# A change to a kernel

A Trainium2 kernel in raw Bass. Each change is traced through the code before it is run; then its result is given, and at the end why.

## The inputs

From the reference program:

~~~python
kernel_name = 'mk_gnn_resnorm_d4_gnn_r32_a93b61'
~~~

The reference program's inputs, by name, type and shape:

~~~text
x: float32 [3125, 256]
src: int32 [50000]
dst: int32 [50000]
edge_attr_50: float32 [50000, 50]
edge_type_2: int32 [50000]
edge_weight: float32 [50000]
L1_gnn_query: float32 [64, 256]
L1_gnn_gate_w1: float32 [512, 256]
L1_gnn_gate_b1: float32 [256]
L1_gnn_gate_w2: float32 [256, 256]
L1_gnn_gate_b2: float32 [256]
L1_gnn_W1: float32 [2, 768, 512]
L1_gnn_q1: float32 [512, 4]
L1_gnn_k1: float32 [512, 4]
L1_gnn_b1: float32 [512]
L1_gnn_W2: float32 [2, 512, 512]
L1_gnn_q2: float32 [512, 4]
L1_gnn_k2: float32 [512, 4]
L1_gnn_b2: float32 [512]
L1_gnn_W3: float32 [2, 512, 128]
L1_gnn_q3: float32 [128, 1]
L1_gnn_k3: float32 [128, 1]
L1_gnn_b3: float32 [128]
L1_gnn_proj_w: float32 [128, 256]
L1_gnn_proj_b: float32 [256]
L2_gnn_aw_W: float32 [256, 256]
L2_gnn_aw_b: float32 [256]
L2_gnn_m1_W: float32 [50, 256]
L2_gnn_m1_b: float32 [256]
L2_gnn_m2_W: float32 [256, 256]
L2_gnn_m2_b: float32 [256]
L2_gnn_o1_W: float32 [256, 256]
L2_gnn_o1_b: float32 [256]
L2_gnn_o2_W: float32 [256, 256]
L2_gnn_o2_b: float32 [256]
L3_gnn_W: float32 [256, 256]
L3_gnn_b: float32 [256]
~~~

## The kernel

This version passes the check below. Parts that the changes do not touch are left out, as marked.

~~~python
from contextlib import ExitStack
import numpy as np
import concourse.bass as bass
from concourse import mybir
F32 = mybir.dt.float32
I32 = mybir.dt.int32
ALU = mybir.AluOpType
ACT = mybir.ActivationFunctionType
AX = mybir.AxisListType
N, E, D = 3125, 50000, 256
P = 125
NT, ET = N // P, E // P
EC = 100
NEC = ET // EC
# ... lines 15 to 18 left out
G = 4
NG = NCH // G
STAGES = NG + 2
NCOL = (STAGES + 2) * G
LV = 6
U = 16
HF = 4
Q4 = U // HF
STEPS = ET + NT - 1
KS = -(-STEPS // U) * U
NODE_SHIFT = 0.5 / P - 0.5
T = 12
NS = KS // T
H4 = 4 * T
MW = 4 * P + 1
TWO_PI_HI, TWO_PI_LO = 6.28125, 0.0019353071795864769
# ... lines 35 to 40 stand in the diff
    for lv in range(LV):
        b = t // (1 << lv)
        masks[:, lv] = ((b[:, None] + 1 == b[None, :]) & (b[None, :] % 2 == 1))[:, None, :]
    ident = np.eye(128, dtype=np.float32)
    masks[:, LV] = ident[:, None, :]
    iota = np.broadcast_to(np.arange(512, dtype=np.float32), (128, 512))
# ... lines 47 to 52 left out
    return dict(c_masks=masks, c_heads=heads, c_ident=ident, c_iota=np.ascontiguousarray(iota), c_column=column, c_tri=tri,
                c_low=np.ascontiguousarray(tri.T))
class Mem:
# ... lines 56 to 64 left out
    def sb(self, name, shape, dt=F32):
        return self.ctx.enter_context(self.nc.sbuf_tensor(f"{self.phase}_{name}_sb", shape, dt))
    def ps(self, name, shape=(128, 512)):
        return self.ctx.enter_context(self.nc.psum_tensor(f"{self.phase}_{name}_ps", list(shape), F32))
    def sem(self, name):
        self.sems.append(self.nc.alloc_semaphore(f"{self.phase}_{name}"))
        return self.sems[-1]
EP, EF = 125, 400
SUBS = 4
WIN = 8
NF = 4
BATCH, NBATCH = 25, 5
SPLIT = 13
def layer0_list(nc, mem, dr, col, turns):
# ... lines 79 to 85 left out
    carry, fresh, rank, place, chunk = (mem.sb(n, [EP, EF]) for n in ("carry", "fresh", "rank", "place", "chunk"))
    planes = mem.sb("planes", [EP, 6, EF])
    offset, total, first = mem.sb("offset", [EP, 1]), mem.sb("total", [EP, 1]), mem.sb("first", [EP, 1])
# ... lines 89 to 93 left out
    NTB = BATCH * SUBS
# ... lines 95 to 108 left out
    vec = nc.vector
    half_rows = (SPLIT, BATCH - SPLIT)
    def pick_tiles(b):
        at = b * NTB
# ... lines 113 to 320 left out
    masks = mem.sb("masks", [128, LV + 1, G, 128])
# ... lines 322 to 344 left out
    vec = nc.vector
# ... lines 346 to 357 left out
            def load(group, q):
                rows = dr["rho"].rearrange("c r -> (c r)")[bass.ds(group * (G * R), G * R)]
                sp.dma_start(rb[q][:].rearrange("p g r -> p (g r)"), rows.partition_broadcast(128)).then_inc(
                    (sems["rb_in0"], sems["rb_in1"])[q], 16)
# ... lines 362 to 571 left out
    shape = [EC, NEC, P]
# ... lines 573 to 576 left out
    k["etile"] = mem.sb("k_etile", [1, KS + U], I32)
# ... lines 578 to 581 left out
    k["place"], k["value"] = mem.sb("k_place", [P, ET], I32), mem.sb("k_value", [P, ET, 2], I32)
    k["bucket"] = mem.sb("k_bucket", [1, KS], I32)
    k["q_row"] = mem.sb("k_q_row", [P, NT], I32)
    k["first"] = mem.sb("k_first", [EC, NEC], I32)
# ... lines 586 to 589 left out
    shape = [EC, NEC, P]
# ... lines 591 to 598 left out
    f = {n: mem.sb("f_" + n, shape) for n in ints}
# ... lines 600 to 617 left out
    landed, floats, counted, placed = (mem.sem("o_" + n) for n in ("landed", "floats", "counted", "placed"))
    stored, back, turned, copied = (mem.sem("o_" + n) for n in ("stored", "back", "turned", "copied"))
    member, summed, taken, cosine = (mem.sem("o_" + n) for n in ("member", "summed", "taken", "cosine"))
    local, ends_made, dl_turned, dl_copied, masked, mask_out = (mem.sem("o_" + n) for n in (
        "local", "ends_made", "dl_turned", "dl_copied", "masked", "mask_out"))
    vec = nc.vector
# ... lines 624 to 663 left out
            vec.memset(keep["etile"][:], 0)
# ... lines 665 to 669 left out
            vec.tensor_copy(keep["first"][:], f["dst"][:, :, 0])
# ... lines 671 to 763 left out
                    vec.tensor_copy(keep["etile"][0:1, 0:KS], ps[0:1, :]).then_inc(taken, 1)
# ... lines 765 to 873 left out
    return dict(pr=projection_buffers(mem, 6, 512, 4), gw1=mem.sb("gw1", [128, 4, D]), gw2=mem.sb("gw2", [128, 2, D]),
                gb1=mem.sb("gb1", [128, 2]), gb2=mem.sb("gb2", [128, 2]), gc=mem.sb("gc", [128, 2]),
                qc=mem.sb("qc", [128, 2]), qb=mem.sb("qb", [128, 2, P]), xb=mem.sb("xb", [P, 2, 512]),
                kb=mem.sb("kb", [P, 2, 8]))
def source_order(nc, mem, dr, keep, gate):
    src, tile, lane = mem.sb("src", [P, ET]), mem.sb("tile", [P, ET]), mem.sb("lane", [P, ET])
    hot, running = mem.sb("hot", [P, NT, ET]), mem.sb("running", [P, NT, ET])
    before, count, base = mem.sb("before", [P, NT]), mem.sb("count", [P, NT]), mem.sb("base", [P, NT])
    place, step = mem.sb("place", [P, ET]), mem.sb("step", [P, ET])
# ... lines 883 to 887 left out
    landed, blanked, cleared, counted, totals, spread, started, passed, listed = (mem.sem(n) for n in (
        "landed", "blanked", "cleared", "counted", "totals", "spread", "begun", "passed", "listed"))
# ... lines 890 to 892 left out
    vec, mm, pr = nc.vector, nc.tensor.matmul, gate["pr"]
# ... lines 894 to 1014 left out
            vec.scalar_tensor_tensor(keep["place"][:], place[:], float(KS), step[:], ALU.mult, ALU.add)
# ... lines 1016 to 1025 left out
def put_queries(nc, qe, keep, t, qsb, sem):
    nc.gpsimd.indirect_dma_start(
        out=qe, out_offset=bass.IndirectOffsetOnAxis(ap=keep["q_row"][:, t:t + 1], axis=0),
        in_=qsb[:, t].rearrange("p r h -> p (r h)"), in_offset=None).then_inc(sem, 16)
def node_tiles(nc, keep, first, count):
    _, tiles = nc.values_load_multi_w_load_instructions(keep["nk"][0:1, bass.ds(first, count)], engines=(mybir.EngineType.DVE,),
                                                        min_val=0, max_val=NT - 1)
    return tiles
def part_tiles(nc, keep, s, engine):
    parts = T // HF
# ... lines 1036 to 1048 stand in the diff
    first = mem.sb("first", [EC, NEC, 2, H])
    flat = agg[0:EC].rearrange("p t f -> p (t f)")
# ... lines 1051 to 1054 left out
    mk = mem.sb("mk", [HT, 3, MW])
    sel = mem.sb("sel", [P, 1, T // HF, HF, P])
# ... lines 1057 to 1059 left out
    hot = mem.sb("hot", [H4, 8 + T])
# ... lines 1061 to 1074 left out
    (landed, held, first_in, edge_in, spread, q_summed, q_taken, blank, cleared) = (nm(n) for n in (
        "landed", "held", "first_in", "edge_in", "spread", "q_summed", "q_taken", "blank", "cleared"))
    cut_made, cut_out = nm("cut_made"), [nm(f"cut_out{p}") for p in range(T // HF)]
    x_in, m_in = [nm(f"x{q}") for q in range(3)], [nm(f"m{q}") for q in range(3)]
    (scored, score_turned, ends_made, ends_listed, carried, carry_turned, ready, exped, grown_made, weights_turned,
     weights_made, mask_used, parted, acted, summed, added) = (nm(n) for n in (
         "scored", "score_turned", "ends_made", "ends_listed", "carried", "carry_turned", "ready", "exped", "grown_made",
# ... lines 1082 to 1087 stand in the diff
            for c in range(NEC):
                nc.gpsimd.indirect_dma_start(
                    out=first[:, c].rearrange("p r h -> p (r h)"), out_offset=None, in_=q_table,
                    in_offset=bass.IndirectOffsetOnAxis(ap=keep["first"][:, c:c + 1], axis=0)).then_inc(first_in, 16)
            for step in range(STEPS):
                q, j = step // T % 3, step % T
                if step >= 3 * T and step % HF == 0:
                    pool.wait_ge(summed, step - 2 * T + HF)
                nc.gpsimd.indirect_dma_start(
                    out=gx[:, q, j, :], out_offset=None, in_=table, in_offset=bass.IndirectOffsetOnAxis(
                        ap=keep["row_step"][:, step:step + 1], axis=0)).then_inc(x_in[q], 16)
        @block.sync
        def _(sp):
# ... lines 1101 to 1105 left out
            sp.dma_start(hot[:], dr["c_heads"]).then_inc(landed, 16)
            for q in range(3):
                sp.dma_start(mk[:, q, :], dr["masks"][q, 0:HT, :]).then_inc(m_in[q], 16)
# ... lines 1109 to 1131 stand in the diff
        def _(act):
            def weights(s):
                act.wait_ge(ready, s + 1)
                nc.scalar.activation(wexp[:], dw[:], ACT.Exp).then_inc(exped, 1)
            def scale(s, q):
                act.wait_ge(weights_made, s + 1)
                for j in range(T):
                    for h in range(H - 1 if j < shared * HF else H):
# ... lines 1140 to 1145 stand in the diff
                nc.scalar.copy(qs[:, :, h], psw[h % 2][0:P, 0:KS]).then_inc(q_taken, 1)
# ... lines 1147 to 1160 stand in the diff
                pe.wait_ge(scored, s + 1)
                pe.nop().then_inc(held, 1)
                nc.tensor.transpose(pst[0:HT, 0:P], al[:].rearrange("p h t -> p (h t)"), ident[0:P, 0:P]).then_inc(
# ... lines 1164 to 1185 left out
            def sums(s, q, p, together):
                n = s * T + p * HF
                for j in range(HF):
# ... lines 1189 to 1196 left out
                    for half in range(banks):
                        at = p * HF + j
# ... lines 1199 to 1203 left out
            pe.nop().then_inc(summed, T)
# ... lines 1205 to 1214 left out
            turn_scores(0)
            list_ends(0)
# ... lines 1217 to 1229 stand in the diff
                            list_ends(s + 1)
                        elif p == 1:
                            turn_carry(s + 1)
                        else:
# ... lines 1234 to 1244 stand in the diff
            vec.memset(ones[:], 1.0)
# ... lines 1246 to 1253 stand in the diff
            for c in range(NEC):
                vec.tensor_copy(qedge[c][:, 0], first[:, c])
# ... lines 1256 to 1342 left out
            def add(n, b, tile, steps):
                dve.wait_ge(summed, n + steps + T)
                here = agg[:, bass.ds(tile, 1), 0:F].rearrange("p o (b f) -> p (o b) f", b=banks)
                vec.tensor_tensor(here, psa[b][0:P, :, 0:BF], here, ALU.add).then_inc(added, steps)
                dve.drain()
            def grow_and_add(n, tile, steps):
                dve.wait_ge(summed, n + steps + T)
                here = agg[:, bass.ds(tile, 1), 0:F].rearrange("p o f -> p (o f)")
                for h in range(H):
                    at, inside = h * (W + 1), h % (H // banks) * (W + 1)
# ... lines 1353 to 1356 left out
            def add_part(s, p, firsts):
                n = s * T + p * HF
                with dve.If(firsts[p] < NT):
                    if p:
# ... lines 1361 to 1374 stand in the diff
                hot_nodes(s, 1)
                firsts = last_head(s, q, 1, loads=True)
                add_part(s, 0, firsts)
                if ahead:
                    spread_over_tiles(s + 1)
                hot_nodes(s, 2)
                last_head(s, q, 2)
# ... lines 1382 to 1387 stand in the diff
                    grow(s + 1)
                    hot_nodes(s + 1, 0)
                add_part(s, 2, firsts)
                if ahead:
                    take_weights(s + 1, nxt)
                    last_head(s + 1, nxt, 0)
# ... lines 1394 to 1399 left out
            hot_nodes(0, 0)
# ... lines 1401 to 1411 stand in the diff
    return dict(stats=mem.sb("stats", [P, 6]), mv=mem.sb("mv", [P, 2]), var=mem.sb("var", [P, 1]),
# ... lines 1413 to 1415 left out
    vec = nc.vector
# ... lines 1417 to 1426 left out
    vec = nc.vector
# ... lines 1428 to 1433 left out
    return dict(blocks=blocks, width=width, heads=heads, outs=outs,
                w=mem.sb("w", [128, blocks, 2, width]), wt=mem.sb("wt", [128, outs, 2, blocks * 128]),
                qk=mem.sb("qk", [128, outs, 2, heads]), wk=mem.sb("wk", [128, blocks, 2, 2 * heads]),
                psx=[mem.ps(f"x{r}") for r in range(2)], psk=mem.ps("k"))
# ... lines 1438 to 1458 left out
def table_row(pr, xsb, r):
    H, W = pr["heads"], pr["width"] // pr["heads"]
# ... lines 1461 to 1464 left out
def nodes_gate(nc, mem, dr, keep, mt, gate):
    LAST, GN, RING = len(GROUPS) - 1, 4, 3
# ... lines 1467 to 1485 left out
    vec, mm = nc.vector, nc.tensor.matmul
# ... lines 1487 to 1647 left out
            def hidden(g):
                n = len(GROUPS[g]) * P
                act.wait_ge(gh_made, g + 1)
                for o in range(2):
                    last = nc.scalar.activation(ght[:, o, 0:n], psg[:, o, 0:n], ACT.Relu, bias=gc[:, o:o + 1])
                last.then_inc(ght_made, 1)
# ... lines 1654 to 1690 left out
            def scale(g):
                dve.wait_ge(rsd_made, g + 1)
                for t in GROUPS[g]:
                    last = vec.tensor_scalar(xn[:, t, :], xn[:, t, :], mv[:, t, 0:1], rsd[:, t:t + 1], ALU.subtract, ALU.mult)
                last.then_inc(x1_made, 1)
# ... lines 1696 to 1740 left out
def nodes_attend(nc, mem, dr, keep, agg, bias, names, width, heads, first):
    F, H = width, heads
    FW, RING, RAW, AHEAD = F + H, 3, 4, 3
# ... lines 1744 to 1758 left out
    vec, mm = nc.vector, nc.tensor.matmul
# ... lines 1760 to 1922 left out
def nodes_mix(nc, mem, dr, keep, agg):
    LAST, GN = len(GROUPS) - 1, 4
# ... lines 1925 to 1935 left out
    psu, psh, psi = mem.ps("u", [128, 2, 512]), mem.ps("h", [128, GN, D]), mem.ps("i")
# ... lines 1937 to 1940 left out
    x_in, grouped = mem.sem("x_in"), mem.sem("grouped")
    h2_out = [mem.sem(f"h2_out{q}") for q in range(2)]
    vec, mm = nc.vector, nc.tensor.matmul
# ... lines 1944 to 1947 left out
    with nc.Block() as block:
# ... lines 1949 to 2063 left out
        def _(dve):
# ... lines 2065 to 2110 left out
            def scale(g):
                dve.wait_ge(rsd_made, g + 1)
                for t in GROUPS[g]:
                    last = vec.tensor_scalar(xa[:, t, :], xb[:, t, :], mv[:, t, 0:1], rsd[:, t:t + 1], ALU.subtract, ALU.mult)
                last.then_inc(x2_made, 1)
# ... lines 2116 to 2133 left out
def quad_tiles(nc, keep, first, count, engine):
    _, values = nc.values_load_multi_w_load_instructions(
        keep["part"][:].rearrange("o s p -> o (s p)")[:, bass.ds(first, count)], engines=(engine,), min_val=0, max_val=NT,
        skip_runtime_bounds_check_because="parts are made on chip as tile numbers below NT, or NT")
# ... lines 2138 to 2171 stand in the diff
            for step in range(STEPS):
                j, n = step % HF, step // HF
                if j == 0 and n >= LAP:
                    pool.wait_ge(ms_made, n - LAP + 1)
                nc.gpsimd.indirect_dma_start(
                    out=gx[:, n % LAP, j, :], out_offset=None, in_=dr["h2"], in_offset=bass.IndirectOffsetOnAxis(
                        ap=keep["src_step"][:, step:step + 1], axis=0)).then_inc(x_in[n % LAP], 16)
        @block.sync
        def _(sp):
            for o in range(2):
                cols = slice(128 * o, 128 * o + 128)
                sp.dma_start(m1[64 * o:64 * o + 50, :], dr["L2_gnn_m1_W"][:, cols]).then_inc(landed, 16)
# ... lines 2184 to 2256 stand in the diff
        def _(act):
            def log(parts):
                for x, lg, _ in parts:
                    nc.scalar.activation(lg[:], x, ACT.Abs)
                act.drain()
                for x, lg, _ in parts:
                    nc.scalar.activation(lg[:], lg[:], ACT.Exp, scale=-1.0)
                act.drain()
                for x, lg, made in parts[::-1]:
                    nc.scalar.activation(lg[:], lg[:], ACT.Ln, scale=0.5, bias=half[0:lg.shape[0], :]).then_inc(made, 1)
# ... lines 2267 to 2305 stand in the diff
                    last = vec.tensor_tensor(here, ps3[0:P, j, :], here, ALU.add)
                    dve.drain()
                    return last
# ... lines 2309 to 2324 stand in the diff
                    if runs(i, r):
# ... lines 2326 to 2328 left out
            for q in range(2):
                vec.memset(ea[:, q], 1.0)
            vec.memset(half[:], 0.5)
            dve.drain()
            dve.nop().then_inc(ea_free, 1)
# ... lines 2334 to 2339 left out
def nodes_filter(nc, mem, dr, keep, agg):
    LAST, GN = len(GROUPS) - 1, 4
# ... lines 2342 to 2344 left out
    b1, half = mem.sb("b1", [128, 2]), mem.sb("half", [128, 1])
    b2, b3 = mem.sb("b2", [P, D]), mem.sb("b3", [P, D])
    ident = mem.sb("ident", [128, 128])
    at, lg, f1, h1 = (mem.sb(n, [128, 2, GN * P]) for n in ("at", "lg", "f1", "h1"))
    x3t, hs = mem.sb("x3t", [128, 2, GN * P]), mem.sb("hs", [P, 2, GN, D + 1])
    xr = mem.sb("xr", [P, NT, D])
    psa, psf = mem.ps("a", [128, 2, 512]), mem.ps("f", [128, 2, 512])
    pso, psh = mem.ps("o", [128, GN, D]), mem.ps("h", [128, GN, D])
    (landed, powered, blank, turned, at_made, hid, log_made, f1_made, h1_made, o_made, o_taken, var_made, rsd_made, x3_made,
     x3_turned, x3t_made, table, h3_made, x3_out, x_in) = (mem.sem(n) for n in (
         "landed", "powered", "blank", "turned", "at_made", "hid", "log_made", "f1_made", "h1_made", "o_made", "o_taken",
         "var_made", "rsd_made", "x3_made", "x3_turned", "x3t_made", "table", "h3_made", "x3_out", "x_in"))
    grouped = mem.sem("grouped")
    h3_out = [mem.sem(f"h3_out{q}") for q in range(2)]
    vec, mm = nc.vector, nc.tensor.matmul
# ... lines 2360 to 2407 left out
            def hidden(g):
                n = len(GROUPS[g]) * P
                pe.wait_ge(at_made, g + 1)
                if g:
                    pe.wait_ge(f1_made, g)
                for o in range(2):
                    for b in range(2):
                        last = mm(psf[:, o, 0:n], w1[:, b, 128 * o:128 * o + 128], at[:, b, 0:n], start=(b == 0), stop=(b == 1))
                last.then_inc(hid, 1)
# ... lines 2417 to 2525 left out
            def scale(g):
                dve.wait_ge(rsd_made, g + 1)
                for t in GROUPS[g]:
                    last = vec.tensor_scalar(xr[:, t, :], xr[:, t, :], mv[:, t, 0:1], rsd[:, t:t + 1], ALU.subtract, ALU.mult)
                last.then_inc(x3_made, 1)
# ... lines 2531 to 2554 left out
def source_mean(nc, mem, dr, keep, agg):
    W, RING = D + 1, 4
    HALVES = STEPS // HF
    TURNS, LEFT = divmod(HALVES, RING)
    gx = mem.sb("gx", [P, RING, HF, W])
    grouped = mem.sb("grouped", [P, KS, 2], I32)
    lane, sel = mem.sb("lane", [P, KS]), mem.sb("sel", [P, 2, HF, P])
# ... lines 2562 to 2566 left out
    listed, landed, x3_in, sel_made, summed, added, var_made, root_made, made, done = (mem.sem(n) for n in (
        "listed", "landed", "x3_in", "sel_made", "summed", "added", "var_made", "root_made", "made", "done"))
    x_in = [mem.sem(f"x{q}") for q in range(RING)]
    vec = nc.vector
# ... lines 2571 to 2573 left out
    with nc.Block() as block:
# ... lines 2575 to 2615 left out
        def _(dve):
# ... lines 2617 to 2664 left out
            for t in range(NT):
                last = vec.tensor_scalar(res[:, t, :], x3[:, t, :], mv[:, t, 0:1], root[:, t:t + 1], ALU.subtract, ALU.mult)
                if t % GROUP == GROUP - 1:
                    last.then_inc(made, 1)
def build(nc, dr):
    for name, shape in (("rho", (NCOL, R)), ("ends", (ET,)), ("masks", (NS, H4, MW)), ("x0", (N, D)), ("x1", (N, D)),
                        ("x2", (N, D)), ("x3", (N, D)), ("xw", (2 * N, 520)), ("xw1", (2 * N, 130)), ("q", (N, 8)),
                        ("q1", (N, 2)), ("qe", (E + N, 8)), ("qe1", (E + N, 2)), ("h1", (N, 512)), ("h2", (N, D)),
# ... lines 2673 to 2678 stand in the diff
    with phase("keep") as keeper:
# ... lines 2680 to 2687 left out
        keep = edge_lists(keeper)
# ... lines 2689 to 2733 left out
    dr = {n: nc.dram_tensor("in_" + n, a.shape, mybir.dt.from_np(a.dtype), kind="ExternalInput").ap()
          for n, a in arrays.items()}
# ... lines 2736 to 2739 left out
~~~

## The check

Each version is built for the chip and then run in the instruction-level simulator with its race detector on. The run must end, and the outputs must be finite and agree with the reference within bounds. A version can fail by a data race, a semaphore race, a deadlock, NaN or inf, wrong values, a read of memory that it has not written, or a refusal by the build. The simulator fills memory that was never written with NaN and refuses most reads of bytes that still belong to an earlier tile. The race detector takes semaphore waits and drains, with what follows from them, as order. Queue order serves between TensorE's matmuls and transposes, except in the row-tile case below; on another engine it does not order a compute instruction's write after an earlier compute instruction's read, whatever the distance. It also counts as data races, when nothing orders them, two engines on one PSUM bank and 32-partition quadrant, reads included; two matmuls from different row tiles of one tiling mode into one bank and quadrant; and two Pool instructions in which different Q7 cores both read or both write the same 16 partitions, the cores being counted from each operand's start partition. A wait on an engine's compute instruction covers its earlier compute instructions. Most reads of SBUF or PSUM bytes last written under another tensor's name are refused, padding included.

## Change 1, to the kernel above

~~~diff
--- before.py
+++ after.py
@@ -35,6 +35,10 @@
 ROUND = 12582912.0
 PI_SAFE = 3.1415925
 BIG = 1.0e30
+LAP = 7
+STORED = 3
+PAIRS = STEPS // (LAP * HF) * 2
+PEEL = 6
 def host_constants():
     t = np.arange(R) % K
     masks = np.zeros((128, LV + 1, G, 128), np.float32)
@@ -1036,13 +1040,105 @@
     _, values = nc.values_load_multi_w_load_instructions(
         keep["part"][:].rearrange("o s p -> o (s p)")[:, bass.ds(s * parts, parts)], engines=(engine,), min_val=0, max_val=NT)
     return values
+FRING = 6
+def filter_buffers(mem):
+    P2 = 2 * P
+    fl = dict(ea=mem.sb("f_ea", [64, 3, P2]), m1=mem.sb("f_m1", [64, D]), m2=mem.sb("f_m2", [128, 2, D]), mb=mem.sb("f_mb", [P, D]),
+              half=mem.sb("f_half", [128, 1]), lgh=[mem.sb(f"f_lgh{q}", [128, 2 * P2]) for q in range(2)],
+              h1=[mem.sb(f"f_h{q}", [128, 2 * P2]) for q in range(2)], lgf=[mem.sb(f"f_lgf{q}", [P, 2 * D]) for q in range(2)],
+              f2=[mem.sb(f"f_f{q}", [P, 2 * D]) for q in range(FRING)], psh=[mem.ps(f"f_h{q}") for q in range(2)],
+              psf=mem.ps("f_f"))
+    fl.update({n: mem.sem("f_" + n) for n in ("landed", "ea_free", "hid", "log1", "h1_made", "filt", "f2_made", "log2", "f_made")})
+    fl["e_in"] = [mem.sem(f"f_e{q}") for q in range(3)]
+    fl["out"] = [mem.sem(f"f_out{q}") for q in range(FRING)]
+    return fl
+def pair_runs(i, c):
+    return not isinstance(i, int) or 0 <= c < PAIRS
+def filter_weights(sp, fl, dr):
+    sp.dma_start(fl["m1"][0:50, :], dr["L2_gnn_m1_W"]).then_inc(fl["landed"], 16)
+    sp.dma_start(fl["m1"][50:51, :], dr["L2_gnn_m1_b"].rearrange("(o c) -> o c", o=1)).then_inc(fl["landed"], 16)
+    sp.dma_start(fl["m2"][:], dr["L2_gnn_m2_W"].rearrange("(b p) o -> p b o", p=128)).then_inc(fl["landed"], 16)
+    sp.dma_start(fl["mb"][:], dr["L2_gnn_m2_b"].partition_broadcast(P)).then_inc(fl["landed"], 16)
+def filter_load(nc, sp, fl, dr, keep, i, c):
+    if pair_runs(i, c):
+        if c >= 3:
+            sp.wait_ge(fl["hid"], i * PEEL + c - 2)
+        first = i * (PEEL // 2 * LAP * HF) + c // 2 * (LAP * HF) + STORED * HF + c % 2 * 2
+        for j in range(2):
+            tile = sp.value_load(keep["etile"][0:1, bass.ds(first + j, 1)], min_val=0, max_val=ET - 1)
+            sp.dma_start(fl["ea"][0:50, c % 3, j * P:(j + 1) * P], dr["ea_t"][:, bass.ds(tile * P, P)]).then_inc(fl["e_in"][c % 3], 16)
+def filter_store(sp, fl, dr, i, c):
+    if pair_runs(i, c):
+        sp.wait_ge(fl["f_made"], i * PEEL + c + 1)
+        sp.dma_start(dr["wf"][:, bass.ds((i * PEEL + c) * (2 * D), 2 * D)], fl["f2"][c % FRING][:]).then_inc(
+            fl["out"][c % FRING], 16)
+def filter_products(nc, pe, fl, i, c):
+    mm, P2 = nc.tensor.matmul, 2 * P
+    if pair_runs(i, c):
+        pe.wait_ge(fl["e_in"][c % 3], i * (32 * PEEL // 3) + 32 * (c // 3 + 1))
+        if c >= 2:
+            pe.wait_ge(fl["h1_made"], i * PEEL + c - 1)
+        for o in range(2):
+            last = mm(fl["psh"][c % 2][:, o * P2:(o + 1) * P2], fl["m1"][0:51, 128 * o:128 * o + 128], fl["ea"][0:51, c % 3, :],
+                      start=True, stop=True)
+        last.then_inc(fl["hid"], 1)
+    u = c - 2
+    if pair_runs(i, u):
+        pe.wait_ge(fl["h1_made"], i * PEEL + u + 1)
+        if u >= 1:
+            pe.wait_ge(fl["f2_made"], i * PEEL + u)
+        for j in range(2):
+            for b in range(2):
+                last = mm(fl["psf"][0:P, j * D:(j + 1) * D], fl["h1"][u % 2][:, b * P2 + j * P:b * P2 + j * P + P], fl["m2"][:, b, :],
+                          start=(b == 0), stop=(b == 1))
+        last.then_inc(fl["filt"], 1)
+def filter_logs(nc, act, fl, i, c):
+    parts = []
+    u = c - 1
+    if pair_runs(i, u):
+        act.wait_ge(fl["hid"], i * PEEL + u + 1)
+        parts.append((fl["psh"][u % 2][:, 0:4 * P], fl["lgh"][u % 2], fl["log1"]))
+    u = c - 4
+    if pair_runs(i, u):
+        act.wait_ge(fl["f2_made"], i * PEEL + u + 1)
+        parts.append((fl["f2"][u % FRING][:], fl["lgf"][u % 2], fl["log2"]))
+    if not parts:
+        return
+    for x, lg, _ in parts:
+        nc.scalar.activation(lg[:], x, ACT.Abs)
+    act.drain()
+    for _, lg, _ in parts:
+        nc.scalar.activation(lg[:], lg[:], ACT.Exp, scale=-1.0)
+    act.drain()
+    for _, lg, made in parts:
+        nc.scalar.activation(lg[:], lg[:], ACT.Ln, scale=0.5, bias=fl["half"][0:lg.shape[0], :]).then_inc(made, 1)
+def filter_sides(nc, dve, fl, i, c):
+    vec = nc.vector
+    u = c - 2
+    if pair_runs(i, u):
+        dve.wait_ge(fl["log1"], i * PEEL + u + 1)
+        if u >= 2:
+            dve.wait_ge(fl["filt"], i * PEEL + u - 1)
+        vec.scalar_tensor_tensor(fl["h1"][u % 2][:], fl["psh"][u % 2][:, 0:4 * P], 0.0, fl["lgh"][u % 2][:], ALU.max,
+                                 ALU.add).then_inc(fl["h1_made"], 1)
+    u = c - 3
+    if pair_runs(i, u):
+        dve.wait_ge(fl["filt"], i * PEEL + u + 1)
+        if u >= FRING:
+            dve.wait_ge(fl["out"][u % FRING], i * (16 * PEEL // FRING) + 16 * (u // FRING))
+        vec.tensor_tensor(fl["f2"][u % FRING][:].rearrange("p (j f) -> p j f", j=2), fl["psf"][0:P, :].rearrange("p (j f) -> p j f", j=2),
+                          fl["mb"][:].unsqueeze(1).broadcast_to([P, 2, D]), ALU.add).then_inc(fl["f2_made"], 1)
+    u = c - 5
+    if pair_runs(i, u):
+        dve.wait_ge(fl["log2"], i * PEEL + u + 1)
+        here = fl["f2"][u % FRING][:]
+        vec.scalar_tensor_tensor(here, here, 0.0, fl["lgf"][u % 2][:], ALU.max, ALU.add).then_inc(fl["f_made"], 1)
 def attention(nc, mem, dr, keep, agg, heads, width, layer):
     H, W = heads, width // heads
     F, HT, PART = H * (W + 1), heads * T, P * 2 * heads
     table, q_table, qe = (dr[n if H == 4 else n + "1"] for n in ("xw", "q", "qe"))
     shared = 2 if H == 4 else 0
     banks = 2 if H == 4 else 1
-    turn = 6 if H == 4 else 3
     BF = F // banks
     gx = mem.sb("gx", [P, 3, T, F + H])
     qs = mem.sb("qs", [P, KS, H])
@@ -1082,6 +1178,7 @@
          "weights_turned", "weights_made", "mask_used", "parted", "acted", "summed", "added"))
     vec, mm = nc.vector, nc.tensor.matmul
     PARTS = T // HF
+    fl = filter_buffers(mem) if H == 1 else None
     with nc.Block() as block:
         @block.gpsimd
         def _(pool):
@@ -1109,23 +1206,41 @@
             edges = qe[0:E, :].rearrange("(c p l) s -> c p (l s)", p=EC, l=P)
             for c in range(NEC):
                 sp.dma_start(flat[:, c * PART:(c + 1) * PART], edges[c]).then_inc(edge_in, 16)
-            def store_cuts(s):
+            def next_mask(s, q):
+                sp.wait_ge(mask_used, s + 1)
+                sp.dma_start(mk[:, q, :], dr["masks"][bass.ds(s + 3, 1), 0:HT, :].rearrange(
+                    "o p c -> p (o c)")).then_inc(m_in[q], 16)
+            def block_with_filters(s, q, i, c, last=False):
+                filter_load(nc, sp, fl, dr, keep, i, c + 2)
                 for p in range(PARTS):
                     sp.wait_ge(cut_made, s * PARTS + p + 1)
                     sp.dma_start(dr["hots"][:, bass.ds((s * T + p * HF) * P, HF * P)], cuts[:, p].rearrange("p j n -> p (j n)")).then_inc(
                         cut_out[p], 16)
-            with sp.Fori(0, NS // 3 - 1) as i:
-                for q in range(3):
-                    sp.wait_ge(mask_used, 3 * i + q + 1)
-                    sp.dma_start(mk[:, q, :], dr["masks"][bass.ds(3 * i + q + 3, 1), 0:HT, :].rearrange(
-                        "o p c -> p (o c)")).then_inc(m_in[q], 16)
-                    if H == 1:
-                        store_cuts(3 * i + q)
+                    if p == 0 and not last:
+                        next_mask(s, q)
+                filter_store(sp, fl, dr, i, c - 6)
             if H == 1:
-                for s in range(NS - 3, NS):
-                    store_cuts(s)
+                filter_weights(sp, fl, dr)
+                sp.wait_ge(fl["ea_free"], 1)
+                for c in range(2):
+                    filter_load(nc, sp, fl, dr, keep, 0, c)
+                for s in range(PEEL):
+                    block_with_filters(s, s % 3, 0, s)
+                with sp.Fori(0, NS // PEEL - 2) as i:
+                    for q in range(PEEL):
+                        block_with_filters(i * PEEL + PEEL + q, q % 3, i, PEEL + q)
+                for s in range(NS - PEEL, NS):
+                    block_with_filters(s, s % 3, 0, s, s + 3 >= NS)
+                for c in range(NS, PAIRS + 6):
+                    filter_store(sp, fl, dr, 0, c - 6)
                 for p in range(PARTS):
                     sp.wait_ge(cut_out[p], 16 * (NS + 1))
+                for q in range(FRING):
+                    sp.wait_ge(fl["out"][q], 16 * len(range(q, PAIRS, FRING)))
+            else:
+                with sp.Fori(0, NS // 3 - 1) as i:
+                    for q in range(3):
+                        next_mask(3 * i + q, q)
             for q in range(3):
                 sp.wait_ge(m_in[q], 16 * (NS // 3))
         @block.scalar
@@ -1140,6 +1255,8 @@
                         here = gx[:, q, j, h * (W + 1):(h + 1) * (W + 1)]
                         last = nc.scalar.activation(here, here, ACT.Copy, scale=wt[q][:, h, j:j + 1])
                     last.then_inc(acted, 1)
+            if H == 1:
+                nc.scalar.preload_act_table_set("natural_log_exp_and_others")
             act.wait_ge(blank, 1)
             for h in range(H):
                 act.wait_ge(q_summed, h + 1)
@@ -1147,14 +1264,28 @@
             nc.scalar.activation(agg[:, 0:spread_tiles, 0:F], zero[:].unsqueeze(2).broadcast_to([P, spread_tiles, F]),
                                  ACT.Copy).then_inc(cleared, 1)
             weights(0)
-            with act.Fori(0, NS // 3 - 1) as i:
+            def block_with_filters(s, q, i, c, last=False):
+                scale(s, q)
+                if not last:
+                    weights(s + 1)
+                filter_logs(nc, act, fl, i, c)
+            if H == 1:
+                for s in range(PEEL):
+                    block_with_filters(s, s % 3, 0, s)
+                with act.Fori(0, NS // PEEL - 2) as i:
+                    for q in range(PEEL):
+                        block_with_filters(i * PEEL + PEEL + q, q % 3, i, PEEL + q)
+                for s in range(NS - PEEL, NS):
+                    block_with_filters(s, s % 3, 0, s, s == NS - 1)
+            else:
+                with act.Fori(0, NS // 3 - 1) as i:
+                    for q in range(3):
+                        scale(3 * i + q, q)
+                        weights(3 * i + q + 1)
                 for q in range(3):
-                    scale(3 * i + q, q)
-                    weights(3 * i + q + 1)
-            for q in range(3):
-                scale(NS - 3 + q, q)
-                if q < 2:
-                    weights(NS - 2 + q)
+                    scale(NS - 3 + q, q)
+                    if q < 2:
+                        weights(NS - 2 + q)
         @block.tensor
         def _(pe):
             def turn_scores(s):
@@ -1217,13 +1348,13 @@
             turn_carry(0)
             turn_weights(0, 0)
             turn_scores(1)
-            def block_of(s, q, ahead):
+            def block_of(s, q, ahead, filters=None):
                 tiles = part_tiles(nc, keep, s, mybir.EngineType.PE)
                 for p in range(PARTS):
                     pe.wait_ge(parted, s * PARTS + p + 1)
                     with pe.If(tiles[p] < NT):
                         sums(s, q, p, True)
-                    with pe.If(tiles[p] > NT - 1):
+                    with pe.Else():
                         sums(s, q, p, False)
                     if ahead:
                         if p == 0:
@@ -1234,11 +1365,23 @@
                             turn_weights(s + 1, (q + 1) % 3)
                 if ahead > 1:
                     turn_scores(s + 2)
-            with pe.Fori(0, NS // 3 - 1) as i:
+                if filters is not None:
+                    filter_products(nc, pe, fl, filters[0], filters[1])
+            if H == 1:
+                pe.wait_ge(fl["landed"], 16 * 4)
+                for s in range(PEEL):
+                    block_of(s, s % 3, 2, (0, s))
+                with pe.Fori(0, NS // PEEL - 2) as i:
+                    for q in range(PEEL):
+                        block_of(i * PEEL + PEEL + q, q % 3, 2, (i, PEEL + q))
+                for s in range(NS - PEEL, NS):
+                    block_of(s, s % 3, min(2, NS - 1 - s), (0, s))
+            else:
+                with pe.Fori(0, NS // 3 - 1) as i:
+                    for q in range(3):
+                        block_of(3 * i + q, q, 2)
                 for q in range(3):
-                    block_of(3 * i + q, q, 2)
-            for q in range(3):
-                block_of(NS - 3 + q, q, 2 - q)
+                    block_of(NS - 3 + q, q, 2 - q)
         @block.vector
         def _(dve):
             dve.wait_ge(landed, 48)
@@ -1246,8 +1389,13 @@
             vec.memset(zero[:], 0.0)
             vec.memset(state_f[:, 0:1], -BIG)
             vec.memset(state_b[:], -BIG)
+            if H == 1:
+                vec.memset(fl["ea"][:], 1.0)
+                vec.memset(fl["half"][:], 0.5)
             dve.drain()
             dve.nop().then_inc(blank, 1)
+            if H == 1:
+                dve.nop().then_inc(fl["ea_free"], 1)
             vec.memset(agg[:, spread_tiles:NT + 1, 0:F], 0.0)
             dve.wait_ge(first_in, 16 * NEC)
             dve.wait_ge(edge_in, 16 * NEC)
@@ -1361,14 +1509,14 @@
                         add(n, p, firsts[p], HF)
                     else:
                         grow_and_add(n, firsts[0], HF)
-                with dve.If(firsts[p] > NT - 1):
+                with dve.Else():
                     tiles = node_tiles(nc, keep, n, HF)
                     for j in range(HF):
                         if p or j:
                             add(n + j, (p + j) % 3, tiles[j], 1)
                         else:
                             grow_and_add(n, tiles[0], 1)
-            def block_of(s, i, q, ahead):
+            def block_of(s, i, q, ahead, filters=None):
                 nxt, later = (q + 1) % 3, (q + 2) % 3
                 if ahead:
                     spread_in_tiles(s + 1, nxt, i + (q + 1) // 3 + 1)
@@ -1382,6 +1530,8 @@
                 add_part(s, 1, firsts)
                 if ahead:
                     shift(s + 1, nxt)
+                if filters is not None:
+                    filter_sides(nc, dve, fl, filters[0], filters[1])
                 if ahead > 1:
                     score(s + 2, later, i + (q + 2) // 3 + 1)
                 if ahead:
@@ -1401,11 +1551,21 @@
             take_weights(0, 0)
             last_head(0, 0, 0)
             dve.wait_ge(cleared, 1)
-            with dve.Fori(0, NS // turn - 1) as i:
-                for q in range(turn):
-                    block_of(turn * i + q, i * (turn // 3) + q // 3, q % 3, 2)
-            for s in range(NS - turn, NS):
-                block_of(s, s // 3, s % 3, min(2, NS - 1 - s))
+            if H == 1:
+                dve.wait_ge(fl["landed"], 16 * 4)
+                for s in range(PEEL):
+                    block_of(s, s // 3, s % 3, 2, (0, s))
+                with dve.Fori(0, NS // PEEL - 2) as i:
+                    for q in range(PEEL):
+                        block_of(i * PEEL + PEEL + q, i * (PEEL // 3) + (PEEL + q) // 3, q % 3, 2, (i, PEEL + q))
+                for s in range(NS - PEEL, NS):
+                    block_of(s, s // 3, s % 3, min(2, NS - 1 - s), (0, s))
+            else:
+                with dve.Fori(0, NS // PEEL - 1) as i:
+                    for q in range(PEEL):
+                        block_of(PEEL * i + q, i * (PEEL // 3) + q // 3, q % 3, 2)
+                for s in range(NS - PEEL, NS):
+                    block_of(s, s // 3, s % 3, min(2, NS - 1 - s))
 def rows(ap, t, base=0):
     return ap[bass.ds(t * P + base, P), :]
 def norm_buffers(mem):
@@ -2138,34 +2298,45 @@
     return values
 def filter_sum(nc, mem, dr, keep, agg):
     C4 = HF * P
-    LAP = 4
     QUADS = STEPS // HF
-    LOOPS = (QUADS - 6) // LAP
+    MADE = LAP - 1
+    LOOPS = QUADS // LAP - 1
+    TOTAL = QUADS - QUADS // LAP
+    MS = [0, 1, 0, 1, 0, 1, 2]
     gx = mem.sb("gx", [P, LAP, HF, D])
     ea = mem.sb("ea", [128, 2, HF, P])
     m1, m2, mb = mem.sb("m1", [128, 128]), mem.sb("m2", [128, 2, D]), mem.sb("mb", [P, D])
     half = mem.sb("half", [128, 1])
     lg1, h1 = ([mem.sb(f"{n}{q}", [128, 2, C4]) for q in range(2)] for n in ("lg1", "h1"))
-    f2, lg2, ms = ([mem.sb(f"{n}{q}", [P, HF, D]) for q in range(2)] for n in ("f2", "lg2", "ms"))
-    sel = mem.sb("sel", [P, 2, HF, P])
+    f2, lg2 = ([mem.sb(f"{n}{q}", [P, HF, D]) for q in range(2)] for n in ("f2", "lg2"))
+    ms = [mem.sb(f"ms{q}", [P, HF, D]) for q in range(3)]
+    wf = mem.sb("wf", [P, HF, D])
+    sel = mem.sb("sel", [P, LAP, HF, P])
     ps1, ps2, ps3 = [mem.ps(f"1{q}", [128, 2, 512]) for q in range(2)], mem.ps("2", [128, HF, D]), mem.ps("3", [128, HF, D])
     (landed, ea_free, hid, log1_made, h1_made, filt, f2_made, log2_made, ms_made,
      summed, added) = (mem.sem(n) for n in (
          "landed", "ea_free", "hid", "log1_made", "h1_made", "filt", "f2_made", "log2_made", "ms_made",
          "summed", "added"))
-    x_in = [mem.sem(f"x{q}") for q in range(LAP)]
-    e_in, hot_in = ([mem.sem(f"{n}{q}") for q in range(2)] for n in ("e", "hot"))
+    w_in = mem.sem("w_in")
+    x_in, hot_in = ([mem.sem(f"{n}{q}") for q in range(LAP)] for n in ("x", "hot"))
+    e_in = [mem.sem(f"e{q}") for q in range(2)]
     vec, mm = nc.vector, nc.tensor.matmul
     def runs(i, r):
         return not isinstance(i, int) or 0 <= LAP * i + r < QUADS
-    def later(i, r, first):
-        return not isinstance(i, int) or LAP * i + r >= first
+    def computed(i, k):
+        return not isinstance(i, int) or 0 <= MADE * i + k < TOTAL
+    def later(i, k, first):
+        return not isinstance(i, int) or MADE * i + k >= first
+    def place(k):
+        return k // MADE * LAP + k % MADE + (k % MADE >= STORED)
     def laps(engine, lap):
         lap(-1, LAP)
         with engine.Fori(0, LOOPS) as i:
             lap(i, LAP)
         for i in range(LOOPS, -(-QUADS // LAP)):
             lap(i, min(LAP, QUADS - i * LAP))
+    def made_in(count):
+        return [(r, r - (r > STORED)) for r in range(count)]
     with nc.Block() as block:
         @block.gpsimd
         def _(pool):
@@ -2184,73 +2355,86 @@
                 sp.dma_start(m1[64 * o + 50:64 * o + 51, :], dr["L2_gnn_m1_b"].rearrange("(o c) -> o c", o=1)[:, cols]).then_inc(landed, 16)
             sp.dma_start(m2[:], dr["L2_gnn_m2_W"].rearrange("(b p) o -> p b o", p=128)).then_inc(landed, 16)
             sp.dma_start(mb[:], dr["L2_gnn_m2_b"].partition_broadcast(P)).then_inc(landed, 16)
-            def load(i, r):
-                if runs(i, r):
-                    if later(i, r, 2):
-                        sp.wait_ge(hid, i * LAP + r - 1)
+            def load(i, k):
+                if computed(i, k):
+                    _, tiles = nc.values_load_multi_w_load_instructions(
+                        keep["etile"][0:1, bass.ds((i * LAP + place(k)) * HF, HF)], engines=(mybir.EngineType.SP,), min_val=0,
+                        max_val=ET - 1, skip_runtime_bounds_check_because="edge tiles are made on chip within 0 and ET - 1")
+                    if later(i, k, 2):
+                        sp.wait_ge(hid, i * MADE + k - 1)
                     for j in range(HF):
-                        tile = sp.value_load(keep["etile"][0:1, bass.ds((i * LAP + r) * HF + j, 1)], min_val=0, max_val=ET - 1)
                         for o in range(2):
-                            sp.dma_start(ea[64 * o:64 * o + 50, r % 2, j, :], dr["ea_t"][:, bass.ds(tile * P, P)]).then_inc(e_in[r % 2], 16)
+                            sp.dma_start(ea[64 * o:64 * o + 50, k % 2, j, :], dr["ea_t"][:, bass.ds(tiles[j] * P, P)]).then_inc(e_in[k % 2], 16)
             def load_hots(i, r):
                 if runs(i, r):
-                    if later(i, r, 2):
-                        sp.wait_ge(summed, i * LAP + r - 1)
-                    sp.dma_start(sel[:, r % 2].rearrange("p j n -> p (j n)"), dr["hots"][:, bass.ds((i * LAP + r) * (HF * P), HF * P)]).then_inc(
-                        hot_in[r % 2], 16)
+                    if not isinstance(i, int) or i * LAP + r >= LAP:
+                        sp.wait_ge(summed, i * LAP + r - LAP + 1)
+                    sp.dma_start(sel[:, r % LAP].rearrange("p j n -> p (j n)"), dr["hots"][:, bass.ds((i * LAP + r) * (HF * P), HF * P)]).then_inc(
+                        hot_in[r % LAP], 16)
+            def load_made(i):
+                if runs(i, STORED):
+                    if not isinstance(i, int) or i:
+                        sp.wait_ge(ms_made, i * LAP + STORED + 1 - LAP)
+                    sp.dma_start(wf[:].rearrange("p j f -> p (j f)"), dr["wf"][:, bass.ds(i * (HF * D), HF * D)]).then_inc(w_in, 16)
             def lap(i, count):
-                for r in range(count):
-                    load(i, r + 5)
-                    load_hots(i, r + 2)
+                for r, k in made_in(count):
+                    if r == STORED:
+                        load_made(i + 1)
+                    else:
+                        load(i, k + 5)
+                    load_hots(i, r + LAP)
             sp.wait_ge(ea_free, 1)
-            load(-1, 4)
             laps(sp, lap)
             for q in range(2):
-                sp.wait_ge(e_in[q], 32 * HF * (QUADS // 2))
-                sp.wait_ge(hot_in[q], 16 * (QUADS // 2))
+                sp.wait_ge(e_in[q], 32 * HF * len(range(q, TOTAL, 2)))
+            for q in range(LAP):
+                sp.wait_ge(hot_in[q], 16 * len(range(q, QUADS, LAP)))
+            sp.wait_ge(w_in, 16 * (PAIRS // 2))
         @block.tensor
         def _(pe):
-            def hidden(i, r):
-                if runs(i, r):
-                    pe.wait_ge(e_in[r % 2], i * (LAP // 2 * 32 * HF) + (r // 2 + 1) * (32 * HF))
-                    if later(i, r, 2):
-                        pe.wait_ge(h1_made, i * LAP + r - 1)
+            def hidden(i, k):
+                if computed(i, k):
+                    pe.wait_ge(e_in[k % 2], i * (MADE // 2 * 32 * HF) + (k // 2 + 1) * (32 * HF))
+                    if later(i, k, 2):
+                        pe.wait_ge(h1_made, i * MADE + k - 1)
                     for o in range(2):
-                        last = mm(ps1[r % 2][:, o, 0:C4], m1[64 * o:64 * o + 51, :],
-                                  ea[64 * o:64 * o + 51, r % 2].rearrange("p j e -> p (j e)"), start=True, stop=True)
+                        last = mm(ps1[k % 2][:, o, 0:C4], m1[64 * o:64 * o + 51, :],
+                                  ea[64 * o:64 * o + 51, k % 2].rearrange("p j e -> p (j e)"), start=True, stop=True)
                     last.then_inc(hid, 1)
-            def filters(i, r):
-                if runs(i, r):
-                    pe.wait_ge(h1_made, i * LAP + r + 1)
-                    if later(i, r, 1):
-                        pe.wait_ge(f2_made, i * LAP + r)
+            def filters(i, k):
+                if computed(i, k):
+                    pe.wait_ge(h1_made, i * MADE + k + 1)
+                    if later(i, k, 1):
+                        pe.wait_ge(f2_made, i * MADE + k)
                     for j in range(HF):
                         for b in range(2):
-                            last = mm(ps2[0:P, j, :], h1[r % 2][:, b, j * P:j * P + P], m2[:, b, :], start=(b == 0), stop=(b == 1))
+                            last = mm(ps2[0:P, j, :], h1[k % 2][:, b, j * P:j * P + P], m2[:, b, :], start=(b == 0), stop=(b == 1))
                     last.then_inc(filt, 1)
             def sums(i, r, tile):
                 def ready():
                     pe.wait_ge(ms_made, i * LAP + r + 1)
                     pe.wait_ge(added, i * LAP + r + 1)
-                    pe.wait_ge(hot_in[r % 2], i * (LAP // 2 * 16) + (r // 2 + 1) * 16)
+                    pe.wait_ge(hot_in[r], i * 16 + 16)
                 with pe.If(tile < NT):
                     ready()
                     for j in range(HF):
-                        last = mm(ps3[0:P, 0, :], sel[:, r % 2, j, :], ms[r % 2][:, j, :], start=(j == 0), stop=(j == HF - 1))
+                        last = mm(ps3[0:P, 0, :], sel[:, r, j, :], ms[MS[r]][:, j, :], start=(j == 0), stop=(j == HF - 1))
                     last.then_inc(summed, 1)
-                with pe.If(tile > NT - 1):
+                with pe.Else():
                     ready()
                     for j in range(HF):
-                        last = mm(ps3[0:P, j, :], sel[:, r % 2, j, :], ms[r % 2][:, j, :], start=True, stop=True)
+                        last = mm(ps3[0:P, j, :], sel[:, r, j, :], ms[MS[r]][:, j, :], start=True, stop=True)
                     last.then_inc(summed, 1)
             def lap(i, count):
                 if runs(i, 0):
                     tiles = quad_tiles(nc, keep, i * LAP, count, mybir.EngineType.PE)
-                for r in range(count):
-                    hidden(i, r + 4)
+                for r, k in made_in(count):
+                    if r != STORED:
+                        hidden(i, k + 4)
                     if runs(i, r):
                         sums(i, r, tiles[r])
-                    filters(i, r + 3)
+                    if r != STORED:
+                        filters(i, k + 3)
             pe.wait_ge(landed, 16 * 6)
             laps(pe, lap)
         @block.scalar
@@ -2267,39 +2451,47 @@
             hidden = [(ps1[q][:, :, 0:C4], lg1[q], log1_made) for q in range(2)]
             filters = [(f2[q][:], lg2[q], log2_made) for q in range(2)]
             def lap(i, count):
-                for r in range(count):
+                for r, k in made_in(count):
+                    if r == STORED:
+                        continue
                     parts = []
-                    if runs(i, r + 1):
-                        act.wait_ge(f2_made, i * LAP + r + 2)
-                        parts.append(filters[(r + 1) % 2])
-                    if runs(i, r + 3):
-                        act.wait_ge(hid, i * LAP + r + 4)
-                        parts.append(hidden[(r + 3) % 2])
+                    if computed(i, k + 1):
+                        act.wait_ge(f2_made, i * MADE + k + 2)
+                        parts.append(filters[(k + 1) % 2])
+                    if computed(i, k + 3):
+                        act.wait_ge(hid, i * MADE + k + 4)
+                        parts.append(hidden[(k + 3) % 2])
                     log(parts)
             nc.scalar.preload_act_table_set("natural_log_exp_and_others")
             act.wait_ge(ea_free, 1)
             laps(act, lap)
         @block.vector
         def _(dve):
-            def make_h1(i, r):
-                if runs(i, r):
-                    dve.wait_ge(log1_made, i * LAP + r + 1)
-                    if later(i, r, 2):
-                        dve.wait_ge(filt, i * LAP + r - 1)
-                    vec.scalar_tensor_tensor(h1[r % 2][:], ps1[r % 2][:, :, 0:C4], 0.0, lg1[r % 2][:], ALU.max, ALU.add).then_inc(
+            def make_h1(i, k):
+                if computed(i, k):
+                    dve.wait_ge(log1_made, i * MADE + k + 1)
+                    if later(i, k, 2):
+                        dve.wait_ge(filt, i * MADE + k - 1)
+                    vec.scalar_tensor_tensor(h1[k % 2][:], ps1[k % 2][:, :, 0:C4], 0.0, lg1[k % 2][:], ALU.max, ALU.add).then_inc(
                         h1_made, 1)
-            def make_f2(i, r):
-                if runs(i, r):
-                    dve.wait_ge(filt, i * LAP + r + 1)
-                    vec.tensor_tensor(f2[r % 2][:], ps2[0:P], mb[:].unsqueeze(1).broadcast_to([P, HF, D]), ALU.add).then_inc(
+            def make_f2(i, k):
+                if computed(i, k):
+                    dve.wait_ge(filt, i * MADE + k + 1)
+                    vec.tensor_tensor(f2[k % 2][:], ps2[0:P], mb[:].unsqueeze(1).broadcast_to([P, HF, D]), ALU.add).then_inc(
                         f2_made, 1)
             def products(i, r):
                 if runs(i, r):
-                    dve.wait_ge(log2_made, i * LAP + r + 1)
-                    vec.scalar_tensor_tensor(f2[r % 2][:], f2[r % 2][:], 0.0, lg2[r % 2][:], ALU.max, ALU.add)
-                    dve.drain()
-                    dve.wait_ge(x_in[r % LAP], i * (16 * HF) + (r // LAP + 1) * (16 * HF))
-                    vec.tensor_tensor(ms[r % 2][:], f2[r % 2][:], gx[:, r % LAP], ALU.mult).then_inc(ms_made, 1)
+                    at, k = r % LAP, r // LAP * MADE + r % LAP - (r % LAP > STORED)
+                    if at == STORED:
+                        dve.wait_ge(w_in, i * 16 + 16)
+                        made = wf
+                    else:
+                        dve.wait_ge(log2_made, i * MADE + k + 1)
+                        made = f2[k % 2]
+                        vec.scalar_tensor_tensor(made[:], made[:], 0.0, lg2[k % 2][:], ALU.max, ALU.add)
+                        dve.drain()
+                    dve.wait_ge(x_in[at], i * (16 * HF) + (r // LAP + 1) * (16 * HF))
+                    vec.tensor_tensor(ms[MS[at]][:], made[:], gx[:, at], ALU.mult).then_inc(ms_made, 1)
             def add(i, r, tile):
                 def one(to, j):
                     here = agg[:, bass.ds(to, 1), 0:D].rearrange("p o f -> p (o f)")
@@ -2309,16 +2501,17 @@
                 with dve.If(tile < NT):
                     dve.wait_ge(summed, i * LAP + r + 1)
                     one(tile, 0)
-                with dve.If(tile > NT - 1):
+                with dve.Else():
                     dve.wait_ge(summed, i * LAP + r + 1)
                     tiles = node_tiles(nc, keep, (i * LAP + r) * HF, HF)
                     for j in range(HF):
                         one(tiles[j], j)
                 dve.nop().then_inc(added, 1)
             def lap(i, count):
-                for r in range(count):
-                    make_f2(i, r + 2)
-                    make_h1(i, r + 3)
+                for r, k in made_in(count):
+                    if r != STORED:
+                        make_f2(i, k + 2)
+                        make_h1(i, k + 3)
                     if r == 0 and runs(i, 0):
                         tiles = quad_tiles(nc, keep, i * LAP, count, mybir.EngineType.DVE)
                     products(i, r + 1)
@@ -2673,6 +2866,7 @@
                         ("h3", (N, D + 1))):
         dr[name] = nc.dram_tensor("scratch_" + name, shape, F32, kind="Internal").ap()
     dr["hots"] = nc.dram_tensor("scratch_hots", (P, KS * P), F32, kind="Internal").ap()
+    dr["wf"] = nc.dram_tensor("scratch_wf", (P, PAIRS * 2 * D), F32, kind="Internal").ap()
     dr["grouped"] = nc.dram_tensor("scratch_grouped", (P * KS, 2), I32, kind="Internal").ap()
     def phase(name):
         return Mem(nc, name)
~~~

### Trace

1. The hunks, in order.
 - Constants: LAP=7, STORED=3, PAIRS=STEPS//28*2, PEEL=6.
 - Filter helpers: `filter_buffers` (SBUF `f_*`, PSUM `f_h0`, `f_h1`, `f_f`, nine semaphores plus the `f_e` and `f_out` rings) and load, store, product, log and side stages. `turn` goes.
 - `attention`: `fl` for H == 1; sync, scalar, tensor and vector loops peeled 6 + Fori + 6; two `If` pairs become `If`/`Else`; memsets of `ea` and `half`.
 - `filter_sum`: LAP 4 to 7, quad 3 of each lap read from DRAM `wf`, three `ms`, seven `sel` slots, one semaphore per slot.
 - `build`: scratch `wf` of (P, PAIRS*2*D).

2. Sizes. P=125, NT=25, ET=400, STEPS=424, KS=432, T=12, NS=36. QUADS=106. 424//28=15, so PAIRS=30. LOOPS=106//7-1=14, TOTAL=106-15=91. Laps run at i=-1, the Fori over 0..13, then i=14 with 7 and i=15 with min(7, 106-105)=1. Stored quads are 7i+3 for i=0..14, fifteen of them, two pairs each, 30 in all. DRAM `wf` holds 30*512=15360 columns; quad i reads 1024 columns at 1024i, and pairs 2i, 2i+1 write 512 each there. These agree.

3. Does `filter_load` fetch the right tiles? first = i*(3*28) + c//2*28 + 12 + c%2*2. Pair c=0 covers steps 12,13 and c=1 steps 14,15: quad 3, steps 12..15. With global pair 6i+c, 84i = (6i/2)*28. Right. In the Fori, i=0..NS//PEEL-3, which is 0..3 for bounds (0, 4), and c=PEEL+q, so the global index is 6i+6+q and s = 6i+6+q. s runs 6..29; the tail is 30..35. Good.

4. In the sync block, load is called with c+2 and `pair_runs` for a symbolic i is always true. Largest: i=3, c=11, load c=13: global 31, which is at or beyond PAIRS=30. Is that an overrun? Fori i=3, q=5 gives s=29, load index 18+11+2=31. Check the Fori bounds: `Fori(0, NS // PEEL - 2)` is Fori(0, 4). If the end were exclusive, i=0..3, covering 6+4*6=30 blocks up to s=29, and the tail starts at 30. Under the older form, `Fori(0, NS//3 - 1)` ran 11 trips of 3, 33 blocks, then the last 3, so exclusive is consistent. Then pairs 30 and 31 are loaded in the Fori at q=4 and q=5 of i=3.

5. Follow pairs 30 and 31. Load 30: first = 3*84 + 12//2*28 + 12 + 0 = 252+168+12 = 432; etile is [1, KS+U] = 448 long, columns 432, 433 inside, and 434, 435 for c=13. The memset `vec.memset(keep["etile"][:], 0)` covers the columns past KS, so the value is 0 and the tile is legal. The loads are real: e_in[0] for c=12 (12%3=0) and e_in[1] for c=13.
 The PE: products at c. In the Fori the largest is global 29. In the tail s=30: `pair_runs(0, 30)` is false. So pairs 30 and 31 are never multiplied. Their loads wait on hid of i*6+c-2 = 18+10=28 and 29, so slot 0 and 1 are free: pair 30 replaces pair 27, whose hid is the 28th. Satisfied. Their semaphores end above what any wait asks; the last PE wait on e_in[0] is pair 27: 320, and pair 30 makes 352. Could pair 30's increments help meet the wait for pair 27? Pair 30 is loaded only after hid 28, after that wait. Safe. The end of the block does not wait for e_in of 30, 31.

6. Does an unawaited DMA matter? The last load writes `f_ea` slots 0 and 1 with no consumer. Later phases reuse the memory after the phase ends. `sp` waits for m_in, cut_out and `out`, none of which covers e_in[0]=352 or e_in[1]=352. Yet the DMAs were issued at blocks 28 and 29; six more blocks follow. The detector takes only waits and drains, with what follows from them, as order, so a later tensor over `f_ea` bytes written in the next phase would be unordered with them, unless the waits before it prove them complete. `Mem`'s exit (lines 56 to 64) is left out. The passing code waits explicitly at the end for each DMA ring (`sp.wait_ge(m_in[q], ...)`, and `sp.wait_ge(e_in[q], ...)` in `filter_sum`), which suggests the phase end does not do so itself. The change waits for `cut_out` and `out` but not `f_e`.

7. Check the e_in wait arithmetic on the PE. Wait value i*(32*6//3)=64i + 32*(c//3+1). Pair g=6i+c in slot c%3: number in slot before is 2i+c//3, each 2 DMAs=32. Right. The slot's next load waits for hid, so the count cannot be filled by a later pair.

8. Other stages. Fori reaches c=6..11, stores c-6: pair 6i+0..5. Tail s=30..35 stores 24..29; extra loop range(36, 36) is empty. Logs at c-1 and c-4; sides c-2, c-3, c-5: the tail drains them to s=34 for pair 29. In the Fori, u = c-2 at c=6 is 4, global 6i+4. No overrun, as offsets are backward. `out` wait: i*16 + 16*(u//6) for u≥6 only; in the Fori u=3..8: for u=3..5 with i≥1 no wait is issued, although f2 slot 3 holds pair 6i-3. Is the reuse guarded?

9. Trace that. i=1, c=6, u=3: global 9, slot 3. Its earlier user is pair 3, whose store must land before the overwrite. The test `if u >= FRING` is 3 >= 6, false, so no wait on out[3]. Pair 3's store is at sync c=9 with i=0, s=9; the DVE writes pair 9 at s=12. With i=0, u=6..8 do wait. So pairs 9, 10, 11 (i=1, u=3,4,5) overwrite f2 slots 3,4,5 with no wait on `out[3..5]`. Could another wait order it? The store DMA reads f2; only its own out[slot] increment marks its completion. DVE waits in the block (log1, filt, log2, e_in chains, hid) rest on loads, not stores. `sp` waits on out only at the end. The sync queue does issue `cuts` DMAs and waits for nothing from `out`.

10. A transitive order would need an instruction waiting on out[3] at 16; the only readers are `filter_sides` for u ≥ 6 and the final waits. For u=6,7,8 the slots are 0,1,2. In the peel u reaches 2. In the tail, c=30..35 and i=0: u=27..32, waits 16*(u//6), fine. So within the Fori slots 3..5 are never waited upon. The DMA read of pair 3 and the DVE write of pair 9 are unordered, certain on every schedule since no wait exists.

11. `filter_sum` briefly. hot_in[r] at 16i+16 per slot; load_hots(i, r+7) waits summed i*7+r+1, right. `place(k)` for k=5..10: k=6 gives 7, k=9 gives 11; negative lap -1 with k=5 is -1 → not computed, k=6..10 → 0..4. MS per lap: 0,1,0,1,0,1,2, then 0: ms reuse is held on the DVE side by the wait on `summed` in `add`. The wf load waits ms_made 7i-3 for i≥1, i.e. quad 7(i-1)+3 done; and i=15 symbolic? load_made(i+1) with Fori i=13 gives 14; i=14 gives int 15 and runs(15,3) is false. w_in totals 15*16. It closes. PSUM in attention H==1 gains two f_h banks and one f_f, the rest left out.

12. Weighing: the space sums cannot be formed, and the build gives no printed reason to refuse. The unawaited loads of pairs 30 and 31 are a possible fault depending on unseen lines. The f2 slots 3..5 reused without a wait on `out` is met first, in the second Fori trip, and it is certain under the detector's rules. The Trainium skill states that the completion semaphore is the ordering a DMA offers, and nothing here waits on it. The forecast is a data race.

Verdict before the run: it fails with a data race (chance of passing: 8 in 100).

### Result

The version failed with a semaphore race.

~~~text
SemaphoreRace: Pool (I-38315) clears semaphore 144:sum3_f_e0 from 352 to 0 but is not ordered after these increments of it, which may then land after it:
  SP (I-27764) (incremented it to 336)
  SP (I-27784) (incremented it to 352)
~~~

## Trying a fix

Steps 5 and 6 found it: the two `SP` increments of `sum3_f_e0`, to 336 and 352, are pair 30's two loads, which only the `Pool` clear follows. Pair 31 leaves `f_e1` the same. Each slot's full count must be awaited in `sp`.

~~~diff
--- before.py
+++ after.py
@@ -1238,4 +1238,6 @@
                 for q in range(FRING):
                     sp.wait_ge(fl["out"][q], 16 * len(range(q, PAIRS, FRING)))
+                for q in range(3):
+                    sp.wait_ge(fl["e_in"][q], 32 * len(range(q, PAIRS + 2, 3)))
             else:
                 with sp.Fori(0, NS // 3 - 1) as i:
~~~

Pairs 0 to 31 are loaded, so the waits ask 352, 352 and 320, exactly what the slots reach; none can hang. They add no buffer. The store reads that step 9 doubts are likely ordered by the later `cuts` stores on the same rings and the `cut_out` waits, likely made by the maker of `cuts`. The remaining risk is a fault in a later phase, such as `filter_sum`, that this stop hid. Chance of passing: 80 in 100.

The patched version passed the check.

The pass confirms that the clear of `f_e0` needed order after pair 30's loads. The final waits ask exactly 352, 352 and 320, so the patch cures the fault; the patched version was not run on a chip. The `f_e1` wait was not tested alone, and the `f_e2` wait asks only what the PE already awaits for pair 29. Pairs 30 and 31 are still loaded for nothing; a bound on the prefetch in `filter_load` would be another place to mend. The remark on `cut_out` guesses at left-out lines.

## Why change 1 failed

The deciding rule, from the message, is that a clear must be ordered after every earlier increment of that semaphore. A loop's prefetch that no consumer awaits leaves such increments open. Before the change attention had no `f_e` semaphores, and its mask loads stopped at the last block and were waited out on `m_in` by `sp`.

Chip harm is unclear. An increment landing after the clear would leave above 0 a semaphore that the Trainium skill's DMA page says must be 0 at first DMA use. The Trainium skill's DMA page also says that an increment lands after earlier writes of its SDMA engine, and later awaited SP DMAs may cover it.

The trace in hindsight. Steps 4 to 6 reached the stray loads, and 352, correctly, but step 6 asked only whether "a later tensor over `f_ea` bytes" would clash. It never asked about the clear of the semaphore. `self.sems.append(...)` and the closing `sp.wait_ge(m_in[q], 16 * (NS // 3))` suggest that semaphores are collected per phase and waited out before it ends, though the lines that clear them are not printed. Comparing 352 with the last wait, 320, pointed to the fault.

Step 10 called the reuse of `f2` slots 3 to 5 "certain on every schedule since no wait exists", and step 12 ranked it above the stray loads, so the forecast named a data race. No printed wait on `out[3]` to `out[5]` guards those `Fori` trips, but the patched version left `filter_sides` and `filter_store` as they were and passed. Step 9's sentence that the DVE waits in the block rest on loads, not stores, spoke for left-out lines, and a direct wait is not the only order. Within one ring a later packet's write comes after an earlier packet's read, and the `cuts` stores of the next block follow the `f2` store on the SP queue, both over 125 rows. If DVE waits on `cut_out` before it remakes `cuts`, which is likely but not printed, the read is over before the slot is rewritten. The simulator's pass does not by itself clear the reuse on a chip.

To carry over. When a prefetch index runs ahead inside a loop whose guard is always true for a symbolic index, compute the last trip's prefetch and compare each semaphore's total increments with the largest value any wait demands before it is cleared. Any excess needs an order before the clear, by a wait on that semaphore or by another chain.
